# A change to a kernel

A Trainium2 kernel in raw Bass. Each change is traced through the code before it is run; then its result is given, and at the end why.

## The inputs

From the reference program:

~~~python
kernel_name = 'mk_seq_postln_d1_jaxref_r8_3d4cdb'
~~~

The reference program's inputs, by name, type and shape:

~~~text
L0_attn_hidden_states: float32 [4, 256, 512]
L0_attn_qkv_w: float32 [12288, 512]
L0_attn_out_w: float32 [512, 4096]
L0_attn_gate_w: float32 [4096, 512]
L0_attn_norm_w: float32 [4096]
L0_ffn_base_W: float32 [512, 512]
L0_ffn_base_b: float32 [512]
L0_ffn_router_W: float32 [15, 512]
L0_ffn_router_b: float32 [15]
L0_ffn_A: float32 [8, 16, 512]
L0_ffn_B: float32 [8, 512, 16]
L0_ffn_expert_map: int32 [15]
~~~

## The kernel

This version passes the check below. Parts that the changes do not touch are left out, as marked.

~~~python
import numpy as np
import concourse.bass as bass
from concourse import mybir
from concourse.alu_op_type import AluOpType as ALU
from contextlib import ExitStack
FP32 = mybir.dt.float32
FP32R = mybir.dt.float32r
I32 = mybir.dt.int32
ACT = mybir.ActivationFunctionType
AX = mybir.AxisListType
P = 128
BATCH, SEQ, HID = 4, 256, 512
TOK = BATCH * SEQ
TT = TOK // P
HEADS, BLOCK = 32, 32
KT = HID // P
HG = 4
GROUPS = HEADS // HG
W = 512
U = 256
# ... lines 21 to 26 stand in the diff
NB = 8
UNIT = {1: 0, 5: 1, 6: 2, 2: 3, 7: 4, 3: 5, 4: 6}
RING = 16
SLOT = {"first_a": 0, "first_b": 4, "qk0": 0, "va": 7, "vb": 14, "oa": 5, "ob": 9, "g01": 13, "qk1": 4, "g23": 11, "qk2": 2, "qk3": 9}
LOADS0 = ["first", "first_a", "first_b", "g01", "qk1", "g23", "qk2", "qk3"]
LOADS = ["qk0", "va", "vb", "oa", "ob", "g01", "qk1", "g23", "qk2", "qk3"]
LAST_GROUP = {"g01": "qk1", "qk1": "qk2", "g23": "qk3", "qk2": "g01", "qk3": "g23"}
STAGED = [0, 3, 5, 7]
TAIL_LOAD = len(LOADS0) + (GROUPS - 1) * len(LOADS)
NLOADS = TAIL_LOAD + 5
TAIL_O, TAIL_BASE = 0, 8
# ... lines 38 to 40 left out
TAIL_BANK = [4, 5, 6, 7, 0, 1, 2, 3]
FFN_BANK = [0, 1, 2, 3, 7, 6, 0, 1]
# ... lines 43 to 57 left out
def build(nc, stream, xt, x, decay, norm_w, base_b, lora_router, router_b, expert_map, ident_in, ones_in, fresh_in, out):
    ctx = ExitStack()
    with ctx:
        def sb(name, shape, dt=FP32):
            return ctx.enter_context(nc.sbuf_tensor(name, shape, dt))
        def sem(name):
            return ctx.enter_context(nc.semaphore(name))
        stage = sb("stage", [P, 2, 8, U])
        wh = sb("wh", [P, RING, U], FP32R)
        wl = sb("wl", [P, RING, U], FP32R)
        xh = sb("xh", [P, 7, TOK], FP32R)
        xl = sb("xl", [P, 7, TOK], FP32R)
        q2 = sb("q2", [P, 2, TOK], FP32R)
        qh, ql = q2[:, 0, :], q2[:, 1, :]
        kh = sb("kh", [P, TOK], FP32R)
        kl = sb("kl", [P, TOK], FP32R)
        v = sb("v", [P, TT, W])
# ... lines 75 to 81 left out
        stg = sb("stg", [P, 4, W])
        first_out, c22_pre, c12_pre, p5s = stg[:, 0, :], stg[:, 1, :], stg[:, 2, :], stg[:, 3, :]
        sfull = sb("sfull", [P, 2, W])
        sq = sb("sq", [P, W])
        bb = sq[:, :]
        sqacc = sb("sqacc", [P, 2, W])
        acc = sb("acc", [P, TT, HID])
# ... lines 89 to 109 left out
        above = sb("above", [P, HG, NROUTE])
        equal = sb("equal", [P, HG, NROUTE])
        taken = sb("taken", [P, HG, NROUTE])
        wsum = sb("wsum", [P, HG, NEXP])
        def flat(ap):
# ... lines 115 to 123 stand in the diff
        quad = acc[:, :, :].rearrange("p t n -> p (t n)").rearrange("p (q n) -> p q n", q=4)
        bch_h = flat(vh[:, :, :])[:, 0:W]
        bch_l = flat(vl[:, :, :])[:, 0:W]
        x8h, x8l = flat(vh[:, :, :]), flat(vl[:, :, :])
        w0h = yh[:, :, :, :].rearrange("p s a n -> p (s a n)").rearrange("p (u n) -> p u n", n=U)
        w0l = yl[:, :, :, :].rearrange("p s a n -> p (s a n)").rearrange("p (u n) -> p u n", n=U)
        ps = ctx.enter_context(nc.psum_tensor("ps", [P, 8, W], FP32))
        B0, B1, B2, B5, S_B = 0, 1, 2, 3, 4
        x_in = [sem(f"x_in{i}") for i in range(8)]
        w_in = [sem(f"w_in{i}") for i in range(2)]
        res_in = [sem(f"res_in{t}") for t in range(TT)]
        zeros_set, x_hi, x_lo, x_sum = sem("zeros_set"), sem("x_hi"), sem("x_lo"), sem("x_sum")
        d_done, d_out = sem("d_done"), sem("d_out")
        t_in = [sem(f"t_in{i}") for i in range(2)]
        t_part, t_sum, t_hi, t_lo = sem("t_part"), sem("t_sum"), sem("t_hi"), sem("t_lo")
        bias_in = sem("bias_in")
        dec_in = [sem(f"dec_in{i}") for i in range(2)]
        const_in, ar_in = sem("const_in"), sem("ar_in")
        stored = [sem(f"stored{t}") for t in range(TT)]
        p_done = {i: sem(f"p{i}_done") for i in range(1, 8)}
        cp01, cp5, cp12 = sem("cp01"), sem("cp5"), sem("cp12")
        c12_added, c22_added = sem("c12_added"), sem("c22_added")
        c11_out, c21_out, c12_out, c22_out = sem("c11_out"), sem("c21_out"), sem("c12_out"), sem("c22_out")
        q0_hi, q1_hi = sem("q0_hi"), sem("q1_hi")
        q0_lo, q1_lo, k0_lo, k1_lo = sem("q0_lo"), sem("q1_lo"), sem("k0_lo"), sem("k1_lo")
        k0_hi, k1_hi = sem("k0_hi"), sem("k1_hi")
        v_hi, v_lo = sem("v_hi"), sem("v_lo")
        s_parts = sem("s_parts")
        sc_done, s_full, s_hi, s_lo = sem("sc_done"), sem("s_full"), sem("s_hi"), sem("s_lo")
        att_done, sq_done, sq_added = sem("att_done"), sem("sq_done"), sem("sq_added")
        att_part, att_full = sem("att_part"), sem("att_full")
        y_done, y_hi, y_lo = sem("y_done"), sem("y_hi"), sem("y_lo")
# ... lines 156 to 161 stand in the diff
        ss_done, meansq_done, rms_done, power_set = sem("ss_done"), sem("meansq_done"), sem("rms_done"), sem("power_set")
        acc_scaled, x_added, last_added, x1_done, var_done = sem("acc_scaled"), sem("x_added"), sem("last_added"), sem("x1_done"), sem("var_done")
        affine_done, ln1_done, bias_added = sem("affine_done"), sem("ln1_done"), sem("bias_added")
        pool_step = sem("pool_step")
        tr_done, tr_hi, tr_lo = sem("tr_done"), sem("tr_hi"), sem("tr_lo")
        hl_done, shifted, exp_done, hw_done = sem("hl_done"), sem("shifted"), sem("exp_done"), sem("hw_done")
        ht_done, ht_hi, ht_lo = sem("ht_done"), sem("ht_hi"), sem("ht_lo")
        ffn_done, ffn_read, out_ready = sem("ffn_done"), sem("ffn_read"), sem("out_ready")
        dve_step = sem("dve_step")
        block = ctx.enter_context(nc.Block())
        def half(i):
            return slice(i * W, i * W + W)
        def tile(t):
            return slice(t * P, t * P + P)
        def att_banks(e, c0, c1):
            return ps[:, S_B + 2 * e:S_B + 2 * e + 2, c0:c1]
        def by_batch(ap):
            return ap.rearrange("p (b n) -> p b n", b=2)
# ... lines 180 to 186 stand in the diff
        def two_tiles(ap):
            return ap.rearrange("p (t n) -> p t n", t=2)
        def pieces(name, u0, u1):
            first = (SLOT[name] + u0) % RING
            n = u1 - u0
# ... lines 192 to 194 left out
        def wait_free(eng, g, name, part):
            n = block_no(g, 0)
            if part == "A":
                if name == "qk0":
                    eng.wait_ge(p_done[4], n - NB + G23 + 1)
                elif name == "va":
                    eng.wait_ge(p_done[4], n - NB + QK2 + 1)
                elif name == "vb":
                    eng.wait_ge(p_done[4], n - NB + QK3 + 1)
                elif name == "oa":
                    eng.wait_ge(p_done[5], n + V1 + 1)
                elif name == "ob":
                    eng.wait_ge(p_done[3], n + V1 + 1)
                elif name == "g01" and g > 0:
                    eng.wait_ge(p_done[4], n + V1 + 1)
                elif name == "qk1":
# ... lines 211 to 214 left out
                elif name == "g23":
                    eng.wait_ge(p_done[1], n + G01 + 1)
                elif name == "qk2":
                    eng.wait_ge(p_done[4], n + G01 + 1)
                elif name == "qk3":
                    eng.wait_ge(p_done[4], n + QK1 + 1)
            else:
                if name == "qk0":
                    eng.wait_ge(p_done[7], n - NB + QK2 + 1)
                elif name == "va":
                    eng.wait_ge(p_done[7], n - NB + QK3 + 1)
                elif name == "vb":
                    eng.wait_ge(p_done[7], n + QK0 + 1)
                elif name == "g01" and g == 0:
                    eng.wait_ge(d_done, 12)
                elif name == "g23":
                    eng.wait_ge(p_done[7], n + G01 + 1)
                elif name == "qk2":
                    eng.wait_ge(p_done[7], n + QK1 + 1)
                elif name == "qk3":
                    eng.wait_ge(p_done[7], n + G23 + 1)
        @block.sync
        def _(sp):
            def block_load(m):
                s = m % 2
                if m >= 2:
                    sp.wait_ge(t_lo, 2 * (m - 2) + 2)
                sp.dma_start(stage[:, s, 0, :], stream[m, :, 0, :]).then_inc(t_in[s], 16)
                sp.dma_start(stage[:, s, 3:8:2, :], stream[m, :, 1:4, :]).then_inc(t_in[s], 16)
            def rows_load(m, n=2):
                s = m % 2
                if m >= 2:
                    sp.wait_ge(t_lo, 2 * (m - 2) + 2)
# ... lines 248 to 299 left out
            sp.dma_start(ar, lora_router).then_inc(ar_in, 16)
# ... lines 301 to 303 left out
            for t in range(TT):
                sp.wait_ge(out_ready, t + 1)
                sp.dma_start(out[tile(t), :], acc[:, t, :]).then_inc(stored[t], 16)
# ... lines 307 to 309 left out
        def _(act):
            def copy(dst, src, **kw):
                return nc.scalar.activation(dst, src, ACT.Copy, **kw)
            def sums_hi(g, name, part):
# ... lines 314 to 318 left out
                for i, (slot, before, n) in enumerate(runs):
                    ins = copy(wh[:, slot:slot + n, :], stage[:, m % 2, u0 + before:u0 + before + n, :])
                    if i == len(runs) - 1:
                        ins.then_inc(t_hi, 1)
            def rows_hi(m, slot, e, head=None):
                act.wait_ge(t_in[m % 2], 32 * ((m + 1) // 2))
                kw = {} if head is None else {"scale": nw[:, head:head + 1]}
                copy(wh[:, slot:slot + 2, :], stage[:, m % 2, 2 * e:2 * e + 2, :], **kw).then_inc(t_hi, 1)
# ... lines 327 to 331 left out
            def u2_copy(n):
# ... lines 333 to 336 left out
                copy(ps[:, B1, :], ps[:, B0, :]).then_inc(cp01, 1)
            def p5_copy(n):
# ... lines 339 to 341 left out
                copy(p5s, ps[:, B5, :]).then_inc(cp5, 1)
            def u3_copy(n):
# ... lines 344 to 348 left out
                copy(ps[:, B2, :], ps[:, B1, :]).then_inc(cp12, 1)
            def silu(dst, src, scale):
                return nc.scalar.activation(dst, src, ACT.Silu, scale=scale)
            def q0_out(n, h):
                act.wait_ge(p_done[2], n + 1)
                act.wait_ge(sc_done, max(2 * h - 1, 0))
                silu(qh[:, half(0)], ps[:, B0, :], -1.0).then_inc(q0_hi, 1)
                act.wait_ge(q1_lo, h)
                silu(first_out, ps[:, B0, :], -1.0).then_inc(c11_out, 1)
            def q1_out(n, h):
                act.wait_ge(p_done[4], n + 1)
                act.wait_ge(sc_done, 2 * h)
                silu(qh[:, half(1)], ps[:, B2, :], -1.0).then_inc(q1_hi, 1)
# ... lines 362 to 416 left out
            def values_hi(h):
# ... lines 418 to 426 left out
                copy(vh[:, :, :], v[:, :, tile(h % HG)]).then_inc(v_hi, 1)
            def scores_hi(h, e):
# ... lines 429 to 431 left out
                copy(sh[:, 2 * e:2 * e + 2, :], sfull[:, :, 0:SC]).then_inc(s_hi, 1)
            def part(h, e):
                act.wait_ge(att_done, 2 * h + e + 1)
                act.wait_ge(sq_added, 2 * h + e)
                copy(by_batch(sq[:, 0:SEQ]), att_banks(e, SEQ, SC)).then_inc(att_part, 1)
# ... lines 437 to 439 left out
            def y_split(g, t):
# ... lines 441 to 443 left out
                copy(yh[:, t % 2, :, :], y[:, :, tile(t)]).then_inc(y_hi, 1)
# ... lines 445 to 469 left out
            def x_piece(dst, i):
                act.wait_ge(x_in[i], 16)
                copy(dst, quad[:, i // 2, half(i % 2)], scale=-1.0).then_inc(x_hi, 1)
            def x_split(i, place):
                act.wait_ge(x_sum, place + 1)
                copy(xh[:, i - 1, :], y[:, place, :]).then_inc(x_hi, 1)
            def first_weights(e):
                act.wait_ge(w_in[e], 16)
                copy(w0h[:, 2 * e:2 * e + 2, :], stage[:, 0, 2 * e:2 * e + 2, :]).then_inc(t_hi, 1)
# ... lines 479 to 481 left out
            def first_group():
# ... lines 483 to 495 left out
                silu(qh[:, half(0)], ps[:, B0, :], -1.0).then_inc(q0_hi, 1)
# ... lines 497 to 503 left out
                silu(qh[:, half(1)], ps[:, B2, :], -1.0).then_inc(q1_hi, 1)
# ... lines 505 to 669 left out
            def gate_out(bank, n, product_, freed, done):
                act.wait_ge(p_done[product_], n + 1)
                act.wait_ge(gate_done, freed)
                tanh(first_out, ps[:, bank, :], -0.5).then_inc(done, 1)
# ... lines 674 to 676 left out
            def y_high(hh, e, gates):
# ... lines 678 to 680 left out
                elif hh == 2:
# ... lines 682 to 684 left out
                copy(yt[hh][0][:, half(e)], y[:, hh, half(e)]).then_inc(yt_hi, 1)
# ... lines 686 to 798 left out
            def lora_weights_hi():
                act.wait_ge(t_in[(TAIL_LOAD + 4) % 2], 32 * ((TAIL_LOAD + 5) // 2))
                act.wait_ge(att_done, 2 * HEADS)
                copy(bch_h, stage[:, (TAIL_LOAD + 4) % 2, 0:2, :].rearrange("p a n -> p (a n)")).then_inc(t_hi, 2)
            def scale_acc(t):
                nc.scalar.activation(acc[:, t, :], acc[:, t, :], ACT.Copy, scale=rms[:, t:t + 1]).then_inc(acc_scaled, 1)
            def variance(n):
# ... lines 806 to 810 left out
                nc.scalar.activation(junk[:, n % TT, :], acc[:, n % TT, :], ACT.Square, scale=HID ** -0.5, bias=centre[:, n:n + 1],
                                     accum_out=var[:, n:n + 1]).then_inc(var_done, 1)
            def normalize(n, done):
                act.wait_ge(affine_done, n + 1)
                nc.scalar.activation(acc[:, n % TT, :], acc[:, n % TT, :], ACT.Identity, scale=rstd[:, n:n + 1],
                                     bias=shift[:, n:n + 1]).then_inc(done, 1)
            def transposed(t):
                act.wait_ge(tr_done, t + 1)
                nc.scalar.activation(xh[:, 0:KT, tile(t)], ps[:, 4 + t % 2, :].rearrange("p (k n) -> p k n", k=KT),
                                     ACT.Copy).then_inc(tr_hi, 1)
            def exponent(f):
                act.wait_ge(shifted, f + 1)
                nc.scalar.activation(prob[:, :, :], prob[:, :, :], ACT.Exp).then_inc(exp_done, 1)
            def lora_transposed(f):
                act.wait_ge(ht_done, f + 1)
                nc.scalar.activation(qh[:, half(f)], ps[:, HT_BANK[f], :], ACT.Copy).then_inc(ht_hi, 1)
            act.wait_ge(rms_done, 1)
            act.wait_ge(o_added, (GROUPS - 1) * TT)
            for t in range(3, 6):
# ... lines 830 to 835 left out
            nc.scalar.activation(arh, ar, ACT.Copy).then_inc(ar_hi, 1)
# ... lines 837 to 854 left out
            normalize(5, ln1_done)
            transposed(4)
            normalize(6, ln1_done)
            variance(7)
            normalize(7, ln1_done)
            transposed(5)
            exponent(0)
            transposed(6)
            transposed(7)
            lora_transposed(0)
            exponent(1)
            lora_transposed(1)
            for t in range(4):
                variance(TT + t)
            for t in range(4):
                normalize(TT + t, out_ready)
            for t in range(4, 7):
                variance(TT + t)
            normalize(TT + 4, out_ready)
            variance(TT + 7)
            for t in range(5, TT):
# ... lines 876 to 879 left out
        def _(dve):
            def minus(dst, full, hi):
                return nc.vector.tensor_tensor(dst, full, f32(hi), ALU.subtract)
            def sums_lo(g, name, part):
# ... lines 884 to 887 left out
                for i, (slot, before, n) in enumerate(runs):
                    ins = minus(wl[:, slot:slot + n, :], stage[:, m % 2, u0 + before:u0 + before + n, :],
                                wh[:, slot:slot + n, :])
                    if i == len(runs) - 1:
                        ins.then_inc(t_lo, 1)
            def rows_lo(m, slot, e, head=None):
                dve.wait_ge(t_hi, 2 * m + e + 1)
                full, hi, lo = stage[:, m % 2, 2 * e:2 * e + 2, :], wh[:, slot:slot + 2, :], wl[:, slot:slot + 2, :]
                if head is None:
                    ins = minus(lo, full, hi)
                else:
                    ins = nc.vector.scalar_tensor_tensor(out=lo, in0=full, scalar=nw[:, head:head + 1], in1=f32(hi),
                                                         op0=ALU.mult, op1=ALU.subtract)
                ins.then_inc(t_lo, 1)
# ... lines 902 to 905 left out
            def c22_add(n):
# ... lines 907 to 912 left out
                nc.vector.tensor_tensor(c22_pre, ps[:, B2, :], p5s, ALU.add).then_inc(c22_added, 1)
            def c12_add(n):
# ... lines 915 to 920 left out
                nc.vector.tensor_tensor(c12_pre, ps[:, B1, :], p5s, ALU.add).then_inc(c12_added, 1)
            def q0_low(n, h):
                dve.wait_ge(q0_hi, h + 1)
                dve.wait_ge(c11_out, n + 1)
                minus(ql[:, half(0)], first_out, qh[:, half(0)]).then_inc(q0_lo, 1)
            def q1_low(n, h):
                dve.wait_ge(q1_hi, h + 1)
                dve.wait_ge(c21_out, n + 1)
                minus(ql[:, half(1)], first_out, qh[:, half(1)]).then_inc(q1_lo, 1)
# ... lines 930 to 940 left out
            def mask(h, e):
# ... lines 942 to 946 left out
                part = att_banks(e, SEQ, W).rearrange("p b (a n) -> p b a n", a=2)
                nc.vector.tensor_tensor(sfull[:, :, SEQ:W].rearrange("p b (a n) -> p b a n", a=2), part,
                                        dec[:, h % 2, 0:P].unsqueeze(1).unsqueeze(1).broadcast_to([P, 2, 2, P]), ALU.mult)
                nc.vector.tensor_tensor(sfull[:, :, 0:SEQ], att_banks(e, 0, SEQ),
                                        dec[:, h % 2, :].unsqueeze(1).broadcast_to([P, 2, SEQ]), ALU.mult)\
                    .then_inc(s_parts, 1)
            def mask_sum(h, e):
                dve.wait_ge(s_parts, 2 * h + e + 1)
                nc.vector.tensor_tensor(sfull[:, :, SEQ:SC], sfull[:, :, SEQ:SC], sfull[:, :, SC:W], ALU.add)\
                    .then_inc(s_full, 1)
            def scores_lo(h, e):
                dve.wait_ge(s_hi, 2 * h + e + 1)
                minus(sl[:, 2 * e:2 * e + 2, :], sfull[:, :, 0:SC], sh[:, 2 * e:2 * e + 2, :]).then_inc(s_lo, 1)
            def add_part(h, e):
                dve.wait_ge(att_part, 2 * h + e + 1)
                nc.vector.tensor_tensor(att_banks(e, P, SEQ), att_banks(e, P, SEQ), by_batch(sq[:, 0:SEQ]), ALU.add)\
                    .then_inc(att_full, 1)
            def gated(h, e):
# ... lines 965 to 972 left out
                nc.vector.scalar_tensor_tensor(out=dst, in0=dst, scalar=1.0, in1=att_banks(e, 0, SEQ),
                                               op0=ALU.add, op1=ALU.mult).then_inc(y_done, 1)
# ... lines 975 to 977 left out
            def out_add(g, t):
# ... lines 979 to 983 left out
                nc.vector.tensor_tensor(acc[:, t, :], acc[:, t, :], ps[:, B5 if t % 2 else B0, :], ALU.add)\
# ... lines 985 to 993 left out
            def x_low(i, dst, hi):
                dve.wait_ge(x_hi, i + 1)
                nc.vector.scalar_tensor_tensor(out=dst, in0=quad[:, i // 2, half(i % 2)], scalar=-1.0, in1=f32(hi),
# ... lines 997 to 1005 left out
            def x_sum_low(i, place):
                dve.wait_ge(x_hi, 9 + place)
                minus(xl[:, i - 1, :], y[:, place, :], xh[:, i - 1, :]).then_inc(x_lo, 1)
            def first_weights(e):
                dve.wait_ge(t_hi, e + 1)
                minus(w0l[:, 2 * e:2 * e + 2, :], stage[:, 0, 2 * e:2 * e + 2, :], w0h[:, 2 * e:2 * e + 2, :])\
                    .then_inc(t_lo, 1)
            def first_low(lo, full, hi, hi_done, place, lo_done):
                dve.wait_ge(hi_done, 1)
                dve.wait_ge(d_out, place)
                minus(lo, full, hi).then_inc(lo_done, 1)
            def first_group():
                first_weights(0)
                x_low(0, xl[:, 0, half(0)], xh[:, 0, half(0)])
                x_low(1, xl[:, 0, half(1)], xh[:, 0, half(1)])
                first_weights(1)
                x_low(2, xl[:, 1, half(0)], xh[:, 1, half(0)])
                x_low(3, xl[:, 1, half(1)], xh[:, 1, half(1)])
                x_low(4, x8l[:, half(0)], x8h[:, half(0)])
                x_low(5, x8l[:, half(1)], x8h[:, half(1)])
                x_low(6, xl[:, 3, half(0)], xh[:, 3, half(0)])
                x_low(7, xl[:, 3, half(1)], xh[:, 3, half(1)])
# ... lines 1028 to 1300 left out
            def mean_square():
                dve.wait_ge(ss_done, 1)
                nc.vector.tensor_scalar(meansq[:, :], ps[:, B5, 0:TT], 4.0 / (HEADS * P), 4.0 * EPS, ALU.mult, ALU.add)\
                    .then_inc(meansq_done, 1)
            nc.vector.memset(f32(s2[:, 0, :, :]).rearrange("p b n -> p (b n)")[:, 0:W], 0.0).then_inc(zeros_set, 1)
# ... lines 1306 to 1326 left out
            def first_residual(t):
                if t < DVE_X:
                    dve.wait_ge(last_added, t + 1)
                    dve.wait_ge(res_in[t], 16)
                    nc.vector.scalar_tensor_tensor(out=acc[:, t, :], in0=acc[:, t, :], scalar=rms[:, t:t + 1],
                                                   in1=res[:, t, :], op0=ALU.mult, op1=ALU.add,
                                                   accum_out=total[:, t:t + 1]).then_inc(x1_done, 1)
                else:
                    dve.wait_ge(t_out, t + 1)
                    dve.wait_ge(x_added, t + 1 - DVE_X)
                    nc.vector.scalar_tensor_tensor(out=acc[:, t, :], in0=ps[:, TAIL_BANK[t], :],
                                                   scalar=rms[:, t:t + 1], in1=acc[:, t, :],
                                                   op0=ALU.mult, op1=ALU.add,
                                                   accum_out=total[:, t:t + 1]).then_inc(x1_done, 1)
            def transposed(t):
                dve.wait_ge(tr_hi, t + 1)
                minus(xl[:, 0:KT, tile(t)], ps[:, 4 + t % 2, :].rearrange("p (k n) -> p k n", k=KT),
                      xh[:, 0:KT, tile(t)]).then_inc(tr_lo, 1)
            each = [P, HG, NROUTE]
            def router_logits(f):
                dve.wait_ge(hl_done, f + 1)
                for b in range(2):
                    lg = hl_bank(f, b)[:, :, NEXP * RANK:NEXP * RANK + NROUTE]
                    link(nc.vector.tensor_tensor(prob[:, 2 * b:2 * b + 2, :], lg,
                                                 rb[:, :].unsqueeze(1).broadcast_to([P, 2, NROUTE]), ALU.add))
# ... lines 1352 to 1354 left out
            def router_top(f):
                dve.wait_ge(exp_done, f + 1)
                link(nc.vector.tensor_reduce(red[:, :], prob[:, :, :], AX.X, ALU.add))
# ... lines 1358 to 1362 left out
            def router_weights(f):
# ... lines 1364 to 1366 left out
                link(nc.vector.tensor_reduce(red[:, :], above[:, :, :], AX.X, ALU.add))
                link(nc.vector.tensor_tensor_scan(taken[:, :, :].rearrange("p t n -> p (t n)"), fresh[:, :],
                                                  equal[:, :, :].rearrange("p t n -> p (t n)"), 0.0,
                                                  ALU.mult, ALU.add))
                link(nc.vector.tensor_tensor(taken[:, :, :], taken[:, :, :],
                                             red[:, :].unsqueeze(2).broadcast_to(each), ALU.add))
                link(nc.vector.scalar_tensor_tensor(out=equal[:, :, :], in0=taken[:, :, :], scalar=float(NEXP),
                                                    in1=equal[:, :, :], op0=ALU.is_le, op1=ALU.mult))
                link(nc.vector.tensor_tensor(above[:, :, :], above[:, :, :], equal[:, :, :], ALU.add))
# ... lines 1376 to 1378 left out
                                             prob[:, :, :].unsqueeze(2).broadcast_to([P, HG, NEXP, NROUTE]),
                                             route[:, :, :].unsqueeze(1).broadcast_to([P, HG, NEXP, NROUTE]), ALU.mult))
                link(nc.vector.tensor_reduce(wsum[:, :, :], wexp[:, :, :, :], AX.X, ALU.add))
                for b in range(2):
                    two = slice(2 * b, 2 * b + 2)
                    nc.vector.tensor_tensor(
# ... lines 1385 to 1396 stand in the diff
            def second_centre(t):
                n = TT + t
                dve.wait_ge(ffn_read, t + 1)
                nc.vector.tensor_scalar(centre[:, n:n + 1], total[:, n:n + 1], -1.0 / HID ** 1.5, None, ALU.mult)\
                    .then_inc(mean2_done, 1)
            def last_addition(t):
                dve.wait_ge(t_out, t + 1)
                dve.wait_ge(o_added, (GROUPS - 1) * TT)
                nc.vector.tensor_tensor(acc[:, t, :], acc[:, t, :], ps[:, TAIL_BANK[t], :], ALU.add)\
# ... lines 1406 to 1419 left out
            minus(arl, ar, arh).then_inc(ar_lo, 1)
# ... lines 1421 to 1428 left out
            dve.wait_ge(t_hi, 2 * NLOADS)
            minus(bch_l, stage[:, (TAIL_LOAD + 4) % 2, 0:2, :].rearrange("p a n -> p (a n)"), bch_h).then_inc(t_lo, 2)
            transposed(4)
            transposed(5)
            dve.wait_ge(route_set, NEXP)
            router_logits(0)
            transposed(6)
# ... lines 1436 to 1445 stand in the diff
            second_centre(1)
            lora_transposed(1)
            second_residual(2)
            second_residual(3)
            second_centre(2)
# ... lines 1451 to 1457 left out
        def _(pool):
# ... lines 1459 to 1463 left out
            def negative_mean(n):
                pool.wait_ge(x1_done, n + 1)
                nc.gpsimd.tensor_scalar(centre[:, n:n + 1], total[:, n:n + 1], -1.0 / HID ** 1.5, None, ALU.mult)\
                    .then_inc(mean_done, 1)
            def affine(n, m=1):
# ... lines 1469 to 1471 left out
                link(nc.gpsimd.tensor_scalar(var[:, tiles], var[:, tiles], EPS, None, ALU.add))
                link(nc.gpsimd.tensor_tensor(rstd[:, tiles], var[:, tiles], half_power[:, 0:m], ALU.pow))
                nc.gpsimd.tensor_tensor(shift[:, tiles], neg_mean[:, tiles], rstd[:, tiles], ALU.mult)                    .then_inc(affine_done, m)
            def add_x(t):
                pool.wait_ge(acc_scaled, t + 1 - DVE_X)
                pool.wait_ge(res_in[t], 16)
                nc.gpsimd.tensor_tensor(acc[:, t, :], acc[:, t, :], res[:, t, :], ALU.add).then_inc(x_added, 1)
            def add_bias(t):
                pool.wait_ge(bias_in, 16)
                pool.wait_ge(tr_done, t + 1)
                nc.gpsimd.tensor_tensor(acc[:, t, :], acc[:, t, :], bb, ALU.add).then_inc(bias_added, 1)
            parts = [0]
            def sums(g, name):
# ... lines 1485 to 1487 left out
                nc.gpsimd.tensor_tensor(stage[:, s, 1:5:3, :], stage[:, s, 0:6:5, :],
                                        stage[:, s, 7:8, :].broadcast_to([P, 2, U]), ALU.add).then_inc(t_part, 1)
                pool.wait_ge(t_part, parts[0] + 1)
                nc.gpsimd.tensor_tensor(stage[:, s, 2, :], stage[:, s, 1, :], stage[:, s, 5, :], ALU.add)\
# ... lines 1492 to 1494 left out
                nc.gpsimd.tensor_tensor(stage[:, s, 6, :], stage[:, s, 2, :], stage[:, s, 3, :], ALU.add)\
# ... lines 1496 to 1499 left out
            def add_squares(h, e):
# ... lines 1501 to 1505 left out
                nc.gpsimd.tensor_tensor(sqacc[:, e, :], sqacc[:, e, :], sq[:, :], ALU.add).then_inc(sq_added, 1)
# ... lines 1507 to 1510 left out
            nc.gpsimd.memset(acc[:, :, :], 0.0).then_inc(acc_zero, 1)
# ... lines 1512 to 1573 left out
        def _(pe):
            def mm3(dst, wt, mv_, start, stop):
                nc.tensor.matmul(dst, wt[0], mv_[0], start=start, stop=False)
                nc.tensor.matmul(dst, wt[0], mv_[1], start=False, stop=False)
                return nc.tensor.matmul(dst, wt[1], mv_[0], start=False, stop=stop)
            def mm3_onto(dst, wt, mv_, start, stop):
                nc.tensor.matmul(dst, wt[0], mv_[0], start=start, stop=False, skip_group_check=True)
                nc.tensor.matmul(dst, wt[0], mv_[1], start=False, stop=False, skip_group_check=True)
                return nc.tensor.matmul(dst, wt[1], mv_[0], start=False, stop=stop, skip_group_check=True)
            def features(i, bank, name, start, stop):
                slot = (SLOT[name] + UNIT[i]) % RING
                for k in range(2):
                    last = mm3_onto(ps[:, bank, :], (wh[:, slot, tile(k)], wl[:, slot, tile(k)]),
                                    (xh[:, i - 1, half(k)], xl[:, i - 1, half(k)]), start and k == 0, stop and k == 1)
                return last
            def values(i, bank, step, start, stop):
                for t in range(2):
                    dst = ps[:, bank, t * U:t * U + U]
                    tok = 2 * step + t
                    for k, name in enumerate(("va", "vb")):
                        slot = (SLOT[name] + UNIT[i]) % RING
                        xs = slice(k * W + tok * P, k * W + tok * P + P)
                        last = mm3_onto(dst, (xh[:, i - 1, xs], xl[:, i - 1, xs]), (wh[:, slot, :], wl[:, slot, :]),
# ... lines 1597 to 1599 left out
            def product(i, bank, n, start=False, stop=False):
                b = place_of(n)
                if b in (V0, V1):
                    last = values(i, bank, b - V0, start, stop)
                else:
                    last = features(i, bank, NAMES[b], start, stop)
                last.then_inc(p_done[i], 1)
            def units_ready(n, part):
                b = place_of(n)
                name = "vb" if b in (V0, V1) else NAMES[b]
                pe.wait_ge(t_lo, 2 * load_no(group_of(n), name) + (1 if part == "A" else 2))
# ... lines 1611 to 1660 left out
            def attention(h, e):
                pe.wait_ge(v_lo, h + 1)
                pe.wait_ge(s_lo, 2 * h + e + 1)
                for b in (2 * e, 2 * e + 1):
                    bank = ps[:, S_B + b, :]
# ... lines 1666 to 1672 left out
            def output(g):
                n = block_no(g, 0)
                for t in range(TT):
                    bank = B5 if t % 2 else B0
# ... lines 1677 to 1683 left out
                    for hh in range(HG):
                        if t == 0 and hh % 2 == 0:
                            pe.wait_ge(t_lo, 2 * load_no(g, "ob" if hh else "oa") + 2)
# ... lines 1687 to 1690 left out
            def plain(x_lo_first, hi, lo, unit, bank, start, stop, first=False):
                if first:
# ... lines 1693 to 1696 left out
                    pe.wait_ge(t_lo, 1)
# ... lines 1698 to 1709 left out
            def first_value(t):
# ... lines 1711 to 1715 left out
                for k in range(KT):
                    if t == 0:
                        pe.wait_ge(t_lo, 3 + k)
                    hi, lo = quarters[k // 2]
# ... lines 1720 to 1724 left out
            def first_group():
# ... lines 1726 to 1730 left out
                pe.wait_ge(t_lo, 2)
# ... lines 1732 to 1859 left out
            for i in range(WARMUP):
                nc.tensor.matmul(ps[:, 7, :], zero[:, 0:P], zero[:, 0:W], start=True, stop=True)
# ... lines 1862 to 1879 left out
            def tail_output(t, heads):
                bank = TAIL_BANK[t]
                if heads[0] == 0:
                    pe.wait_ge(yt_lo, 2 if t < 4 else 4)
                    pe.wait_ge(t_lo, 2 * TAIL_LOAD + 2)
                    if bank >= S_B:
                        pe.wait_ge(y_done, 2 * HEADS - (bank < S_B + 2))
                    elif bank == B0:
                        pe.wait_ge(c11_out, LAST + 1)
                    elif bank == B1:
                        pe.wait_ge(c12_added, LAST + 1)
                    elif bank == B2:
# ... lines 1892 to 1894 left out
                for hh in heads:
                    if hh == 2:
                        pe.wait_ge(yt_lo, 6 if t < 4 else 8)
                        pe.wait_ge(t_lo, 2 * TAIL_LOAD + 4)
                    row = TAIL_O + 2 * hh
                    last = mm3(ps[:, bank, :], (yt[hh][0][:, tile(t)], yt[hh][1][:, tile(t)]),
                               (wh[:, row:row + 2, :], wl[:, row:row + 2, :]), hh == 0, hh == HG - 1)
# ... lines 1902 to 1910 left out
            def transposed(t):
# ... lines 1912 to 1914 left out
                for k in range(KT):
                    last = nc.tensor.transpose(ps[:, 4 + t % 2, tile(k)], acc[:, t, tile(k)], ident[:, :])
                last.then_inc(tr_done, 1)
            def router_and_lora(f):
                if f:
                    pe.wait_ge(tr_lo, TT)
                else:
                    pe.wait_ge(x1_done, 4)
                pe.wait_ge(ar_lo, 1)
                for q in range(4):
                    t = 4 * f + q
                    pe.wait_ge(tr_lo, t + 1)
                    for k in range(KT):
# ... lines 1928 to 1933 stand in the diff
                    pe.wait_ge(t_lo, 2 * NLOADS)
# ... lines 1935 to 1954 stand in the diff
            for t in range(3):
                tail_output(t, range(2))
            sum_of_squares()
            tail_output(3, range(2))
            for t in range(4):
# ... lines 1960 to 1980 left out
            pe.wait_ge(ht_lo, 1)
# ... lines 1982 to 1986 left out
            pe.wait_ge(ht_lo, 2)
# ... lines 1988 to 1991 left out
def decay_tables():
    f = np.float32
    base = f(1.0 / 2.0 ** (8.0 / HEADS))
    factor = f(1.0 - 1 / (32 - 1 + 1e-05) + 1e-05)
    slope = (base ** (np.arange(HEADS, dtype=f) + f(1)) * factor).astype(np.float64)
    d = np.arange(SEQ)[None, :] - np.arange(P)[:, None]
    return np.where(d >= 0, np.exp(-slope[:, None, None] * np.maximum(d, 0)), 0.0).astype(f)
def kernel(L0_attn_hidden_states, L0_attn_qkv_w, L0_attn_out_w, L0_attn_gate_w, L0_attn_norm_w, L0_ffn_base_W,
# ... lines 2000 to 2002 left out
    x = np.ascontiguousarray(L0_attn_hidden_states).reshape(TOK, HID)
    qkv = np.asarray(L0_attn_qkv_w).reshape(HEADS, 3, P, KT, P)
    gate = np.asarray(L0_attn_gate_w).reshape(HEADS, P, KT, P)
    wo = np.asarray(L0_attn_out_w).reshape(HID, HEADS, P).transpose(1, 2, 0)
    def halves(w):
        return [w[:, 2 * i:2 * i + 2, :].transpose(2, 1, 0).reshape(P, U) for i in range(2)]
    def paired(w1, w2):
        (b11, b21), (b12, b22) = halves(w1), halves(w2)
        return np.stack([b11, b21, b22, b12], axis=1)
    def value_block(g, k):
        w = qkv[HG * g:HG * g + HG, 2].reshape(2, 2 * P, KT, P)
        b = [[w[j, :, 2 * i + k, :].T for j in range(2)] for i in range(2)]
        return np.stack([b[0][0], b[1][0], b[1][1], b[0][1]], axis=1)
    def rows(a, b):
        return np.concatenate([a.reshape(P, 2, U), b.reshape(P, 2, U)], axis=1)
    blocks = []
    for g in range(GROUPS):
        h = HG * g
        for name in LOADS if g else LOADS0:
            if g == GROUPS - 1 and name in LAST_GROUP:
                name = LAST_GROUP[name]
            if name == "first":
                (q0, q1), (k0, k1) = halves(qkv[h, 0]), halves(qkv[h, 1])
                blocks.append(np.stack([q0, k0, q1, k1], axis=1))
            elif name[:5] == "first":
                w = qkv[h:h + HG, 2].reshape(W, KT, P).transpose(1, 2, 0)
                k = 2 * (name == "first_b")
                blocks.append(rows(w[k], w[k + 1]))
            elif name[:2] == "qk":
                hh = h + int(name[2])
                blocks.append(paired(qkv[hh, 0], qkv[hh, 1]))
            elif name[0] == "g":
                hh = h + int(name[1])
                blocks.append(paired(gate[hh], gate[hh + 1]))
            elif name[0] == "v":
                blocks.append(value_block(g, int(name == "vb")))
            else:
                hh = h - HG + 2 * (name == "ob")
                blocks.append(rows(wo[hh], wo[hh + 1]))
    wb = np.asarray(L0_ffn_base_W).reshape(HID, KT, P).transpose(1, 2, 0)
# ... lines 2043 to 2053 stand in the diff
    fresh = np.ones((HG, NROUTE), np.float32)
    fresh[:, 0] = 0.0
    arrays = {
        "stream": np.stack(blocks), "xt": xt, "x": x, "decay": decay_tables(),
        "norm_w": np.asarray(L0_attn_norm_w).reshape(HEADS, P).T,
        "base_b": np.asarray(L0_ffn_base_b), "lora_router": lora_router, "router_b": np.asarray(L0_ffn_router_b),
        "expert_map": np.asarray(L0_ffn_expert_map),
        "ident_in": np.eye(P, dtype=np.float32), "ones_in": np.ones((P, 2), np.float32), "fresh_in": fresh.reshape(-1),
    }
    arrays = {n: np.ascontiguousarray(a) for n, a in arrays.items()}
# ... lines 2064 to 2070 left out
~~~

## The check

Each version is built for the chip and then run in the instruction-level simulator with its race detector on. The run must end, and the outputs must be finite and agree with the reference within bounds. A version can fail by a data race, a semaphore race, a deadlock, NaN or inf, wrong values, a read of memory that it has not written, or a refusal by the build. The simulator fills memory that was never written with NaN and refuses most reads of bytes that still belong to an earlier tile.

## Change 1, to the kernel above

~~~diff
--- before.py
+++ after.py
@@ -21,6 +21,8 @@
 SC = SEQ + P
 NEXP, NROUTE, RANK = 8, 15, 16
 AR = NEXP * RANK + 16
+AW = 256
+XB = AW - AR
 SCALING = 2.0
 EPS = 1e-5
 QK0, V0, V1, G01, QK1, G23, QK2, QK3 = range(8)
@@ -115,9 +117,9 @@
             return ap.rearrange("p a n -> p (a n)")
         wexp = flat(sfull[:, :, :])[:, 0:HG * NEXP * NROUTE].rearrange("p (t e i) -> p t e i", t=HG, e=NEXP)
         hw = first_out.rearrange("p (t n) -> p t n", t=HG)
-        ar = flat(sfull[:, :, :])[:, 0:KT * AR].rearrange("p (k n) -> p k n", k=KT)
-        arh = xh[:, 6, 0:KT * AR].rearrange("p (k n) -> p k n", k=KT)
-        arl = xl[:, 6, 0:KT * AR].rearrange("p (k n) -> p k n", k=KT)
+        ar = flat(sfull[:, :, :])[:, 0:KT * AW].rearrange("p (k n) -> p k n", k=KT)
+        arh = xh[:, 6, 0:KT * AW].rearrange("p (k n) -> p k n", k=KT)
+        arl = xl[:, 6, 0:KT * AW].rearrange("p (k n) -> p k n", k=KT)
         res = v
         junk = y[:, :, :].rearrange("p a n -> p (a n)").rearrange("p (t n) -> p t n", t=TT)
         yt = ((kh, kl), (qh, ql), (xh[:, 4, :], xl[:, 4, :]), (xh[:, 5, :], xl[:, 5, :]))
@@ -156,6 +158,7 @@
         o_done, o_added, acc_zero, sqacc_zero = sem("o_done"), sem("o_added"), sem("acc_zero"), sem("sqacc_zero")
         mean_done, mean2_done = sem("mean_done"), sem("mean2_done")
         route_set = sem("route_set")
+        columns_added = sem("columns_added")
         gate_done, yt_hi, yt_lo = sem("gate_done"), sem("yt_hi"), sem("yt_lo")
         ar_hi, ar_lo, b_hi, b_lo = sem("ar_hi"), sem("ar_lo"), sem("b_hi"), sem("b_lo")
         t_out = sem("t_out")
@@ -180,7 +183,7 @@
         def f32(ap):
             return ap.bitcast(FP32)
         def hl_bank(f, b):
-            return ps[:, 6 - 2 * f + b, 0:2 * AR].rearrange("p (t n) -> p t n", t=2)
+            return ps[:, 6 - 2 * f + b, :].rearrange("p (t n) -> p t n", t=2)
         def v_part(b, tokens, pair):
             t = 4 * tokens + 2 * (b - V0)
             return v[:, t:t + 2, pair * U:pair * U + U]
@@ -1385,12 +1388,19 @@
                         hw[:, two, :].rearrange("p t (e r) -> p t e r", e=NEXP),
                         hl_bank(f, b)[:, :, 0:NEXP * RANK].rearrange("p t (e r) -> p t e r", e=NEXP),
                         wsum[:, two, :].unsqueeze(3).broadcast_to([P, 2, NEXP, RANK]), ALU.mult).then_inc(hw_done, 1)
+            def first_columns(f):
+                dve.wait_ge(bias_added, HG * f + HG)
+                for b in range(2):
+                    t = HG * f + 2 * b
+                    nc.vector.tensor_tensor(acc[:, t:t + 2, 0:XB], acc[:, t:t + 2, 0:XB], hl_bank(f, b)[:, :, AR:AW],
+                                            ALU.add).then_inc(columns_added, 1)
             def lora_transposed(f):
                 dve.wait_ge(ht_hi, f + 1)
                 minus(ql[:, half(f)], ps[:, HT_BANK[f], :], qh[:, half(f)]).then_inc(ht_lo, 1)
             def second_residual(t):
                 dve.wait_ge(ffn_done, t + 1)
                 dve.wait_ge(bias_added, t + 1)
+                dve.wait_ge(columns_added, t // 2 + 1)
                 nc.vector.scalar_tensor_tensor(out=acc[:, t, :], in0=ps[:, FFN_BANK[t], :], scalar=1.0, in1=acc[:, t, :],
                                                op0=ALU.mult, op1=ALU.add, accum_out=total[:, TT + t:TT + t + 1])\
                     .then_inc(ffn_read, 1)
@@ -1436,10 +1446,12 @@
             router_top(0)
             transposed(7)
             router_weights(0)
+            first_columns(0)
             router_logits(1)
             lora_transposed(0)
             router_top(1)
             router_weights(1)
+            first_columns(1)
             second_residual(0)
             second_residual(1)
             second_centre(0)
@@ -1928,6 +1940,10 @@
                         last = mm3(hl_bank(f, q // 2)[:, q % 2, :], (xh[:, k, tile(t)], xl[:, k, tile(t)]),
                                    (arh[:, k, :], arl[:, k, :]), k == 0, k == KT - 1)
                 last.then_inc(hl_done, 1)
+            def mm3_first(bank, wt, hi, lo):
+                nc.tensor.matmul(ps[:, bank, :], wt[0], hi, start=True, stop=False, skip_group_check=True)
+                nc.tensor.matmul(ps[:, bank, XB:W], wt[0], lo[:, XB:W], start=False, stop=False, skip_group_check=True)
+                nc.tensor.matmul(ps[:, bank, XB:W], wt[1], hi[:, XB:W], start=False, stop=False, skip_group_check=True)
             def base(t):
                 pe.wait_ge(tr_lo, t + 1)
                 if t == 0:
@@ -1935,20 +1951,25 @@
                 if t < 4:
                     pe.wait_ge(x1_done, t + 5)
                 elif t == 4:
-                    pe.wait_ge(hw_done, 2)
+                    pe.wait_ge(columns_added, 2)
                 elif t == 5:
                     pe.wait_ge(ht_lo, 1)
                 else:
                     pe.wait_ge(ffn_read, t - 5)
                 for k in range(KT):
                     row = TAIL_BASE + 2 * k
-                    mm3(ps[:, FFN_BANK[t], :], (xh[:, k, tile(t)], xl[:, k, tile(t)]),
-                        (wh[:, row:row + 2, :], wl[:, row:row + 2, :]), k == 0, False)
+                    hi, lo = [w[:, row:row + 2, :].rearrange("p a n -> p (a n)") for w in (wh, wl)]
+                    if k == 0:
+                        mm3_first(FFN_BANK[t], (xh[:, k, tile(t)], xl[:, k, tile(t)]), hi, lo)
+                    else:
+                        mm3_onto(ps[:, FFN_BANK[t], XB:W], (xh[:, k, tile(t)], xl[:, k, tile(t)]), (hi[:, XB:W], lo[:, XB:W]),
+                                 False, False)
             def lora(t):
-                mm3(ps[:, FFN_BANK[t], :], (qh[:, tile(t)], ql[:, tile(t)]), (bch_h, bch_l),
+                mm3_onto(ps[:, FFN_BANK[t], :], (qh[:, tile(t)], ql[:, tile(t)]), (bch_h, bch_l),
                     False, True).then_inc(ffn_done, 1)
             def lora_transposed(f):
                 pe.wait_ge(hw_done, 2 * f + 2)
+                pe.wait_ge(columns_added, 2 * f + 1)
                 for q in range(4):
                     last = nc.tensor.transpose(ps[:, HT_BANK[f], tile(q)], hw[:, q, :], ident[:, :])
                 last.then_inc(ht_done, 1)
@@ -2043,11 +2064,14 @@
     wB = np.asarray(L0_ffn_B).transpose(0, 2, 1).reshape(NEXP * RANK, HID)
     blocks.append(rows(wo[HEADS - 4], wo[HEADS - 3]))
     blocks.append(rows(wo[HEADS - 2], wo[HEADS - 1]))
-    blocks.append(rows(wb[0], wb[1]))
-    blocks.append(rows(wb[2], wb[3]))
+    rest = wb.copy()
+    rest[:, :, :XB] = 0
+    blocks.append(rows(rest[0], rest[1]))
+    blocks.append(rows(rest[2], rest[3]))
     blocks.append(rows(wB, np.zeros_like(wB)))
     xt = x.reshape(2, W, 2, 2, P).transpose(0, 2, 4, 3, 1).reshape(4, P, 2 * W)
-    lora_router = np.zeros((P, KT, AR), np.float32)
+    lora_router = np.zeros((P, KT, AW), np.float32)
+    lora_router[:, :, AR:] = wb[:, :, :XB].transpose(1, 0, 2)
     lora_router[:, :, :NEXP * RANK] = np.asarray(L0_ffn_A).reshape(NEXP * RANK, KT, P).transpose(2, 1, 0)
     lora_router[:, :, NEXP * RANK:NEXP * RANK + NROUTE] = \
         np.asarray(L0_ffn_router_W).reshape(NROUTE, KT, P).transpose(2, 1, 0)
~~~

### Trace

1. Hunks in order.
   - Constants: `AW = 256`, `XB = AW - AR`. With `AR = 8*16+16 = 144`, `XB = 112`.
   - Views: `ar` (in `sfull`), `arh` (`xh[:, 6]`) and `arl` (`xl[:, 6]`) grow from 576 to 1024 columns.
   - Semaphore: `columns_added` is new.
   - `hl_bank`: now a whole bank viewed as 2 x 256. Banks are 6, 7 for f=0 and 4, 5 for f=1.
   - DVE: `first_columns(f)` adds hl columns 144:256 into `acc[:, t:t+2, 0:112]`; `second_residual` gains a wait; two calls are placed.
   - PE: `mm3_first` is new, and `base` narrows to columns 112:512 except its first matmul. `base(4)` waits `columns_added` 2, `lora` uses `mm3_onto`, and `lora_transposed(f)` adds wait 2f+1.
   - Host: `rest` zeroes the first 112 columns, and `lora_router` becomes [P, 4, 256].

2. Sizes. `sfull` holds 2*512 = 1024 floats per partition, and `KT * AW = 1024` fits exactly. `xh[:, 6, 0:1024]` equals `TOK = 1024`. No SBUF tensor grows. `hl_bank` is 512 fp32, one full 2 KiB bank. Each router matmul writes 256 columns, inside one bank.

3. Do the wider views step on live data? The old `ar` range, 0:576, already entered `sfull[:, 1, 0:64]`, and `arh` entered the second half, `half(1)`, of `xh[:, 6]`. `minus(sl..., sfull[:, :, 0:SC], ...)` reads both rows in one instruction. `features` reads half(1) of unit 7 in the same `product` whose last matmul increments `p_done[7]`. A wait that protected the old range therefore retires readers of the new one. The waits themselves, lines 248 to 299 and 830 to 835, are left out. `wexp` uses `sfull` 0:480, after `minus(arl, ar, arh)` and behind `dve.wait_ge(ar_lo, 1)`, so `ar` is consumed by then. The printed aliases (`yt`, `junk`, `res`, `hw`, `bch_h`) name none of the added columns.

4. Router matmuls. For q=0, `start` at k=0 clears the bank's bits and k=0..3 accumulate columns 0:256. For q=1, `start` clears the whole bank again, but q=0 has finished accumulating and its data stays; the Trainium skill's PSUM page says `first_mm` clears bits, not data. Every column is freshly written. Logits stay at 128:143, and column 143 is padding. Columns 144:256 hold x times the first 112 base columns.

5. Host layout. `wb` is [k, p, out]. `wb[:, :, :XB].transpose(1, 0, 2)` is [P, 4, 112], which matches `lora_router[:, :, AR:]`. The DMA source and `ar` are both [128, 4, 256]. `rows(rest[0], rest[1])` puts 512 columns into two slots of 256, so `"p a n -> p (a n)"` restores out order. `rest` is a copy, so `wb` keeps the values used for `lora_router`, whichever comes first.

6. `base` values. At k=0 `nc.tensor.matmul(ps[:, bank, :], wt[0], hi, start=True...)` writes all 512 columns; columns 0:112 receive x_hi times zero, which is 0, and their bits are set. The remaining eleven matmuls touch 112:512, 400 columns each, with PSUM byte offset 448, a multiple of 4. Does any product disappear? Columns 112:512 get hi*hi, hi*lo and lo*hi for every k. Columns 0:112 take their product from step 4, with the same three terms. `lora` then accumulates over all 512 with `start` False and the last `stop` True. Bits are set everywhere, so nothing is overwritten. The final sum is base + LoRA + bias + x, once each.

7. Legality of the new DVE add. The output and first input are SBUF [P, 2, 112]; the second input is PSUM [P, 2, 112]. That is a single PSUM tensor input, FP32, which the PSUM page allows.

8. Ordering on `acc`. `first_columns(0)` waits `bias_added` 4, and `first_columns(1)` waits 8. Each `add_bias(t)` waits `tr_done` t+1, so PE has read the tile before it changes and Pool has finished before DVE reads. `second_residual(t)` waits `columns_added` t//2+1: t=0 needs 1 (tiles 0,1), t=3 needs 2, t=4 needs 3, t=7 needs 4. That matches the increments exactly. The same-engine read after write, which the VectorE page calls unsafe without a semaphore, is covered. The only incrementer is DVE, so no two sources can meet one wait.

9. PSUM reuse. `base(4)` writes bank 7 after `columns_added` 2, which is the b=1 add of `first_columns(0)` reading bank 7. The `hw` multiply from bank 7 comes earlier on DVE, whose queue is strict FIFO; does dropping `hw_done` lose it? The kernel's own `ins.then_inc(t_lo, 1)` on only the last of several DVE pieces uses the same completion order, and PE's `lora_transposed(0)` also waits `hw_done` 2. `base(5)` writes bank 6 after `ht_lo` 1, issued on DVE after `first_columns(0)`. Banks 0 to 3 keep their `x1_done` and `ffn_read` waits.

10. `lora_transposed(f)` waits `columns_added` 1 for f=0 and 3 for f=1, the b=0 adds, banks 6 and 4. Is `HT_BANK` one of those? Its definition is left out. `base(5)` waits `ht_lo` 1 before writing bank 6, and `base(4)` writes bank 7 with no such wait, which fits `HT_BANK[0]` = 6. For f=1, wait 3 is right if the bank is 4; bank 5 would leave the b=1 read unguarded. This remains unseen.

11. Deadlock. `first_columns(0)` stands after DVE `transposed(7)`, which needs `tr_hi` 8 and hence `tr_done` 8. All `add_bias` waits on PE are then met. `first_columns(1)` needs `bias_added` 8 before `second_residual(0)`. A cycle would need Pool to run some `add_bias` behind `affine(TT...)`, which depends on `var_done` from the second residual. The Pool order, lines 1512 to 1573, is left out. Nothing printed shows such an interleaving, and every transpose is finished well before the second norm.
   - PE side: `lora_transposed(0)` needs only `first_columns(0)`, which needs nothing from later PE work.
   - `base(4)` needs `columns_added` 2, from the same call.
   - `lora_transposed(1)` needs 3, which requires `router_weights(1)`, already needed for `hw_done` 4.

12. Group checks. The base accumulation and `lora` both carry `skip_group_check=True`, so the mix of a 512-column start and 400-column continuations matches the style of `values`. The first write covers the whole bank, so `second_residual` reads no unwritten column.

13. Weighing. The arithmetic, sizes and the printed semaphore counts close. The riskiest new access is the DVE read of `hl_bank(f, b)[:, :, AR:AW]` against PE reuse of those banks, closed by `pe.wait_ge(columns_added, 2)` and `pe.wait_ge(columns_added, 2 * f + 1)`. The remaining risk is the unseen `HT_BANK[1]` (a race) and the unseen Pool order (a deadlock). The forecast is a pass.

Verdict before the run: it passes the check (chance of passing: 80 in 100).

### Result

The version passed the check.

## Why change 1 passed

A near version failed with a data race:

~~~text
PsumBankConflict: PSUM bank conflict (core 0): Activation WRITE(ps) and the earlier PE WRITE(ps) both use PSUM bank 2, partitions 0-31, and nothing orders them: the earlier instruction is PE instruction #5472 and engine Activation is only synchronized with PE instructions through #5460.
Prior Instruction I-13492 :  PE Matmult out=[dt.float32@ps_set+1136:[[4096, 128], [1, 400]]] in=[dt.float32r@wh_set+3696:[[4096, 128], [1, 400]], dt.float32r@xl_set+3328:[[7168, 128], [1, 128]]] start_tensor_calc=False stop_tensor_calc=False tile_size=(128, 128) tile_position=(0, 0) 
[cut]
~~~

From that version to this one (the hunks that bear on the fault; 3 others are left out):

~~~diff
--- before.py
+++ after.py
@@ -822,16 +822,4 @@
                 nc.scalar.activation(xh[:, 0:KT, tile(t)], ps[:, 4 + t % 2, :].rearrange("p (k n) -> p k n", k=KT),
                                      ACT.Copy).then_inc(tr_hi, 1)
-            def first_columns(t):
-                act.wait_ge(hl_done, t // 4 + 1)
-                if t < 4:
-                    act.wait_ge(x1_done, t + 5)
-                elif t == 4:
-                    act.wait_ge(hw_done, 2)
-                    act.wait_ge(columns_done, 4)
-                elif t == 5:
-                    act.wait_ge(ht_lo, 1)
-                else:
-                    act.wait_ge(ffn_read, t - 5)
-                copy(ps[:, FFN_BANK[t], 0:XB], hl_bank(t // 4, t // 2 % 2)[:, t % 2, AR:AW]).then_inc(columns_done, 1)
             def exponent(f):
                 act.wait_ge(shifted, f + 1)
@@ -877,13 +865,7 @@
             transposed(6)
             transposed(7)
-            for t in range(4):
-                first_columns(t)
             lora_transposed(0)
             exponent(1)
-            first_columns(4)
-            first_columns(5)
             lora_transposed(1)
-            first_columns(6)
-            first_columns(7)
             for t in range(4):
                 variance(TT + t)
@@ -1407,4 +1389,10 @@
                         hl_bank(f, b)[:, :, 0:NEXP * RANK].rearrange("p t (e r) -> p t e r", e=NEXP),
                         wsum[:, two, :].unsqueeze(3).broadcast_to([P, 2, NEXP, RANK]), ALU.mult).then_inc(hw_done, 1)
+            def first_columns(f):
+                dve.wait_ge(bias_added, HG * f + HG)
+                for b in range(2):
+                    t = HG * f + 2 * b
+                    nc.vector.tensor_tensor(acc[:, t:t + 2, 0:XB], acc[:, t:t + 2, 0:XB], hl_bank(f, b)[:, :, AR:AW],
+                                            ALU.add).then_inc(columns_added, 1)
             def lora_transposed(f):
                 dve.wait_ge(ht_hi, f + 1)
@@ -1413,4 +1401,5 @@
                 dve.wait_ge(ffn_done, t + 1)
                 dve.wait_ge(bias_added, t + 1)
+                dve.wait_ge(columns_added, t // 2 + 1)
                 nc.vector.scalar_tensor_tensor(out=acc[:, t, :], in0=ps[:, FFN_BANK[t], :], scalar=1.0, in1=acc[:, t, :],
                                                op0=ALU.mult, op1=ALU.add, accum_out=total[:, TT + t:TT + t + 1])\
@@ -1458,8 +1447,10 @@
             transposed(7)
             router_weights(0)
+            first_columns(0)
             router_logits(1)
             lora_transposed(0)
             router_top(1)
             router_weights(1)
+            first_columns(1)
             second_residual(0)
             second_residual(1)
@@ -1957,5 +1952,5 @@
                     pe.wait_ge(x1_done, t + 5)
                 elif t == 4:
-                    pe.wait_ge(hw_done, 2)
+                    pe.wait_ge(columns_added, 2)
                 elif t == 5:
                     pe.wait_ge(ht_lo, 1)
@@ -1964,15 +1959,16 @@
                 for k in range(KT):
                     row = TAIL_BASE + 2 * k
-                    wide = [w[:, row:row + 2, :].rearrange("p a n -> p (a n)")[:, XB:W] for w in (wh, wl)]
-                    mm3_onto(ps[:, FFN_BANK[t], XB:W], (xh[:, k, tile(t)], xl[:, k, tile(t)]), wide, k == 0, False)
+                    hi, lo = [w[:, row:row + 2, :].rearrange("p a n -> p (a n)") for w in (wh, wl)]
+                    if k == 0:
+                        mm3_first(FFN_BANK[t], (xh[:, k, tile(t)], xl[:, k, tile(t)]), hi, lo)
+                    else:
+                        mm3_onto(ps[:, FFN_BANK[t], XB:W], (xh[:, k, tile(t)], xl[:, k, tile(t)]), (hi[:, XB:W], lo[:, XB:W]),
+                                 False, False)
             def lora(t):
-                if t == 0:
-                    pe.wait_ge(t_lo, 2 * NLOADS)
-                pe.wait_ge(columns_done, t + 1)
                 mm3_onto(ps[:, FFN_BANK[t], :], (qh[:, tile(t)], ql[:, tile(t)]), (bch_h, bch_l),
-                         False, True).then_inc(ffn_done, 1)
+                    False, True).then_inc(ffn_done, 1)
             def lora_transposed(f):
                 pe.wait_ge(hw_done, 2 * f + 2)
-                pe.wait_ge(columns_done, 4 if f == 0 else 6)
+                pe.wait_ge(columns_added, 2 * f + 1)
                 for q in range(4):
                     last = nc.tensor.transpose(ps[:, HT_BANK[f], tile(q)], hw[:, q, :], ident[:, :])
~~~

The first 112 base columns now come from the router matmuls, so something must carry them from `hl_bank` into the result. This is the place that could most easily break. Here DVE adds them into SBUF: `nc.vector.tensor_tensor(acc[:, t:t + 2, 0:XB], ...)`, after `dve.wait_ge(bias_added, HG * f + HG)`. No engine but PE writes an `FFN_BANK` bank while its sum is open. DVE reads it only after `ffn_done`.

The near version let ACT write there: `copy(ps[:, FFN_BANK[t], 0:XB], ...)`. For t=2 it waited for `hl_done` 1 and `x1_done` 7, neither of which follows `base(2)`. The message's PE output starts at 1136 = 2*512 + 112 and spans 400 columns. That is `base(2)` in bank 2, with `xl` stationary: the third matmul of a triple. Its partner is `first_columns(2)`: of the ACT writes to PSUM that the diff removes, only this one goes to bank 2, and the waits of `base(2)` are the same in both versions. Columns 0:112 and 112:512 are disjoint, but the message's rule, like the Trainium skill's PSUM page, goes by bank and quadrant.

The bank reads that remain are ordered. `pe.wait_ge(columns_added, 2)` keeps `base(4)` off bank 7 until DVE has read it, and `ht_lo` 1 follows the bank 6 read. `second_residual` waits `columns_added` t//2+1 before it reads `acc`.

On a chip. No chip run of this version is shown, and a pass in the simulator leaves that open.

The trace in hindsight. The forecast was right. Steps 8 and 9 decided it: the sum in `acc` is ordered by `bias_added` and `columns_added`, and bank reuse by `columns_added` and `ht_lo`. Step 11 has one false statement: "`lora_transposed(0)` needs only `first_columns(0)`"; the code also has `pe.wait_ge(hw_done, 2 * f + 2)`, so 2 for f=0. That does not change the deadlock result. Steps 3, 9, 10 and 11 rested on left-out lines: the load waits, the value of `HT_BANK`, the PE call order and the Pool order. The pass settles, for the simulator, the doubts about a race at `HT_BANK[1]` and a deadlock through Pool.

To carry over. When a change moves part of a matmul's output to another route, check which engine writes the PSUM bank still being accumulated: disjoint columns do not separate two engines in one bank and quadrant, so a part that another engine writes there must be ordered against every matmul in that bank and quadrant, or go elsewhere, as here to SBUF.
